# A change to a kernel

A Trainium2 kernel in raw Bass. Each change is traced through the code before it is run; then its result is given, and at the end why.

## The inputs

From the reference program:

~~~python
kernel_name = 'mk_rec_standalone_d1_rec_r8_b0fd76'
_drawn_inputs = setup_inputs
def setup_inputs(seed: int=0):
    np.random.seed(seed)
    _w = jnp.asarray
    def _rec_inputs():
        import jax
        import jax.numpy as jnp
        _rk = jax.random.key(seed)
        r_x = -0.000104943 + 0.999951 * jax.random.normal(jax.random.fold_in(_rk, 1), (512, 64, 768), jnp.float32)
        r_D = jax.random.randint(jax.random.fold_in(_rk, 2), (512,), 0, 4, jnp.int32)
        return (r_x, r_D)
    r_x, r_D = _rec_inputs()
    def _L0_rec_setup():
        import jax, jax.numpy as jnp
        import numpy as np
        B, L, DM, H, E, HD = (512, 64, 768, 4, 8, 384)
        EPS = 1e-05
        key = jax.random.key(seed)
        ks = jax.random.split(key, 10)
        s = lambda k, sh: jax.random.normal(k, sh, jnp.float32) * 0.02
        return dict(x=jax.random.normal(ks[0], (B, L, DM), jnp.float32), D=jax.random.randint(ks[1], (B,), 0, H), aw=s(ks[2], (DM,)), gW1=s(ks[3], (H, DM, HD)), gb1=jnp.zeros((H, HD), jnp.float32), gW2=s(ks[4], (H, HD, E)), gb2=jnp.zeros((H, E), jnp.float32), eW1=s(ks[5], (E, DM, DM)), eb1=jnp.zeros((E, DM), jnp.float32), bn1_g=jnp.ones((E, DM), jnp.float32), bn1_b=jnp.zeros((E, DM), jnp.float32), eW2=s(ks[6], (E, DM, HD)), eb2=jnp.zeros((E, HD), jnp.float32), bn2_g=jnp.ones((E, HD), jnp.float32), bn2_b=jnp.zeros((E, HD), jnp.float32), hW=s(ks[7], (H, HD, 2)), hb=jnp.zeros((H, 2), jnp.float32))
    _L0_rec_all = _L0_rec_setup()
    _L0_rec_in = {k: v for k, v in _L0_rec_all.items() if k in ('aw', 'gW1', 'gb1', 'gW2', 'gb2', 'eW1', 'eb1', 'bn1_g', 'bn1_b', 'eW2', 'eb2', 'bn2_g', 'bn2_b', 'hW', 'hb')}
    del _L0_rec_all
    return {'r_x': r_x, 'r_D': r_D, 'L0_rec_aw': _L0_rec_in['aw'], 'L0_rec_gW1': _L0_rec_in['gW1'], 'L0_rec_gb1': _L0_rec_in['gb1'], 'L0_rec_gW2': _L0_rec_in['gW2'], 'L0_rec_gb2': _L0_rec_in['gb2'], 'L0_rec_eW1': _L0_rec_in['eW1'], 'L0_rec_eb1': _L0_rec_in['eb1'], 'L0_rec_bn1_g': _L0_rec_in['bn1_g'], 'L0_rec_bn1_b': _L0_rec_in['bn1_b'], 'L0_rec_eW2': _L0_rec_in['eW2'], 'L0_rec_eb2': _L0_rec_in['eb2'], 'L0_rec_bn2_g': _L0_rec_in['bn2_g'], 'L0_rec_bn2_b': _L0_rec_in['bn2_b'], 'L0_rec_hW': _L0_rec_in['hW'], 'L0_rec_hb': _L0_rec_in['hb']}
def setup_inputs(seed=0):
    import zlib
    import numpy as np
    out = dict(_drawn_inputs(seed))
    spreads = {'L0_rec_gb1': (0.0, 0.8),
     'L0_rec_gb2': (0.0, 2.0),
     'L0_rec_eb1': (0.0, 0.8),
     'L0_rec_bn1_g': (1.0, 0.6),
     'L0_rec_bn1_b': (0.0, 0.8),
     'L0_rec_eb2': (0.0, 2.0),
     'L0_rec_bn2_g': (1.0, 0.6),
     'L0_rec_bn2_b': (0.0, 2.0),
     'L0_rec_hb': (0.0, 2.0)}
    factors = {'r_x': 8.0,
     'L0_rec_aw': 8.0,
     'L0_rec_gW1': 8.0,
     'L0_rec_gW2': 8.0,
     'L0_rec_eW1': 8.0,
     'L0_rec_eW2': 8.0,
     'L0_rec_hW': 2.767}
    for name, (base, spread) in spreads.items():
        noise = np.random.default_rng([zlib.crc32(name.encode()), seed]).standard_normal(out[name].shape)
        drawn = base * np.exp(spread * noise) if base else spread * noise
        out[name] = jnp.asarray(drawn.astype(out[name].dtype))
    for name, factor in factors.items():
        out[name] = (out[name] * factor).astype(out[name].dtype)
    return out
~~~

## The kernel

This version passes the check below. Parts that the changes do not touch are left out, as marked.

~~~python
from contextlib import ExitStack
import concourse.bass as bass
from concourse import mybir
F32 = mybir.dt.float32
F32R = mybir.dt.float32r
BF16 = mybir.dt.bfloat16
I32 = mybir.dt.int32
ALU = mybir.AluOpType
ACT = mybir.ActivationFunctionType
AX = mybir.AxisListType
P = 128
EPS = 1e-05
BN_SCALE = float((1.0 + EPS) ** -0.5)
CHUNK = 256
CG = 4
ROUND_TILES = 8
RING_ROUNDS = 4
BLOCK_ROUNDS = 8
RAW = 4
SPLIT = 3
AHEAD = 2
KU = 3
MT = 3
UNIT_COLS = MT * P
WIN = 30
LOW = 32
ZB = 4
BANKS = 7
IN_FLIGHT = 4
NATIVE = 3
BUSY_FROM = 12
THIRDS = 3
def rec_kernel(nc, x, D, aw, gW1, gb1, gW2, gb2, eW1, eb1, bn1_g, bn1_b, eW2, eb2, bn2_g, bn2_b, hW, hb, out):
    B, L, DM = x.shape
    H, _, HD = gW1.shape
    E = eW1.shape[0]
    KT = DM // P
    HT = HD // P
    NCH = B // CHUNK
    CB = CHUNK // P
    NBLK = B // P
    ROUNDS = NBLK * BLOCK_ROUNDS
# ... lines 43 to 47 left out
    with ExitStack() as ctx:
        def sb(name, shape, dt=F32):
            return ctx.enter_context(nc.sbuf_tensor(name, shape, dt))
        def psum(name, shape):
            return ctx.enter_context(nc.psum_tensor(name, shape, F32))
        def sem(name):
            return ctx.enter_context(nc.semaphore(name))
        PANELS = []
# ... lines 56 to 63 left out
        UNITS = [(c, kind, q, half) for c, kind, q in PANELS for half in range(2)]
        SLOTS = len(UNITS)
        PANEL_AT = {p: n for n, p in enumerate(PANELS)}
        def is_native(c, q):
            return c == 0 and q < NATIVE
        def panel_of(c, kind, q):
            return PANEL_AT[(c, kind, q)]
        def unit_of(c, kind, q, half):
            return 2 * PANEL_AT[(c, kind, q)] + half
        def is_split(u):
            c, kind, q, _ = UNITS[u]
            return kind != "c" or not is_native(c, q)
        SPLITS = []
        for u in range(SLOTS):
            SPLITS.append((SPLITS[-1] if SPLITS else 0) + is_split(u))
        SPLIT_UNITS = [u for u in range(SLOTS) if is_split(u)]
        def raw_slot(u):
            return (SPLITS[u] - 1) % RAW
        def split_slot(u):
            return (SPLITS[u] - 1) % SPLIT
        def tiles(panel, m):
            return MT * panel + m + 1
        def is_wide(panel):
            c, kind, _ = PANELS[panel]
            return c == NCH - 1 and kind in "ab"
        def joined_count(panel, m):
            return MT * sum(is_wide(p) for p in range(panel)) + (m + 1) * is_wide(panel)
        def read_count(panel, m):
            return tiles(panel, m) - joined_count(panel, m)
        WIDE_FROM = MT * PANEL_AT[(NCH - 1, "a", 0)]
        def bank_of(panel, m):
            t = MT * panel + m
            return t % ZB if t < WIDE_FROM else (t - WIDE_FROM) % BANKS
        SPLIT_EXPERTS = [(c, q) for c in range(NCH) for q in range(E) if not is_native(c, q)]
        SPLIT_EXPERT_AT = {e: n for n, e in enumerate(SPLIT_EXPERTS)}
        def h1_count(c, q, panel):
            return 2 * SPLIT_EXPERT_AT[(c, q)] + panel + 1
        def before_expert(c, q):
            if q:
                return c, q - 1
            return (c - 1, E - 1) if c else None
        def h1_slot(c, q, panel):
            at = unit_of(c, "ab"[panel], q, 1) + 2
            if panel == 0 and q and not is_native(c, q - 1):
                at = max(at, unit_of(c, "c", q - 1, 0) + 2)
            return min(at, unit_of(c, "c", q, panel) - 1)
# ... lines 110 to 113 left out
        ADD_SLOT = {unit_of(c, "c", q, 1) + 2: (c, q) for c in range(NCH) for q in range(E) if (c, q) != (NCH - 1, E - 1)}
        GATE_SLOT = {unit_of(c, "c", q, (c, q) != (NCH - 1, E - 1)): (c, q) for c in range(NCH) for q in range(E)}
        def gate_at(c):
            return unit_of(c, "g", 0, 0)
        GATE_LOGITS, GATE_COPY, GATE_PICK, GATE_NORM, GATE_TURN = (
            {gate_at(c) + n: c for c in range(NCH)} for n in (2 * H, 2 * H + 1, 2 * H + 2, 2 * H + 3, 2 * H + 4))
        HEAD_SLOT = gate_at(1) + 4
        FIRST_ROUNDS = CB * BLOCK_ROUNDS
        SLOT_THIRD = THIRDS * FIRST_ROUNDS + 1
        REST_SLOTS = (3, 32, 41)
        def x_at(s):
            at = SLOT_THIRD + s - sum(rest <= s for rest in REST_SLOTS)
            return (at // THIRDS, at % THIRDS) if s not in REST_SLOTS else ((at + 1) // THIRDS, None)
        def to_score(third):
            return range(3 * third, min(3 * third + 3, ROUND_TILES))
        BLOCK_SLOT = {s: b for s in range(SLOTS) for b in range(CB, NBLK) if x_at(s) == (BLOCK_ROUNDS * (b + 1) + 1, 0)}
        assert max(BLOCK_SLOT) + 3 <= gate_at(1)
        xring = sb("xring", [P, RING_ROUNDS, CG, 2, DM + 4])
# ... lines 132 to 141 left out
        norm = sb("norm", [P, 1])
        pwin = sb("pwin", [P, ROUND_TILES, WIN + 32])
        rows = sb("rows", [P, DM])
        feat = sb("feat", [P, NCH, KT, 2, CHUNK], F32R)
        feat_hi, feat_lo = feat[:, :, :, 0, :], feat[:, :, :, 1, :]
        ident = sb("ident", [P, P])
        wraw = sb("wraw", [P, RAW, KU, UNIT_COLS])
        whi = sb("whi", [P, SPLIT, KU, UNIT_COLS], F32R)
        wlo = sb("wlo", [P, SPLIT, KU, UNIT_COLS], F32R)
        h1 = sb("h1", [P, KT, CHUNK])
        with nc.sbuf_tensor("w2raw", [P, 2, KU, UNIT_COLS], F32) as w2raw:
# ... lines 153 to 177 left out
        scale = sb("scale", [P, E * (KT + HT)])
# ... lines 179 to 190 left out
        banks = psum("banks", [P, BANKS, 512])
        z_ps, feat_ps, soft_ps = banks[:, 0:ZB, :], banks[:, ZB:ZB + 2, :], banks[:, ZB + 2, :]
# ... lines 193 to 203 left out
        x_loaded = [[sem(f"x_loaded{r}_{j}") for j in range(CG)] for r in range(RING_ROUNDS)]
        w_loaded = [sem(f"w_loaded{s}") for s in range(RAW)]
# ... lines 206 to 217 left out
        mask_ready = sem("mask_ready")
        scores_turned = sem("scores_turned")
        max_ready = sem("max_ready")
        exp_ready = sem("exp_ready")
        ones_set = sem("ones_set")
        norm_ready = sem("norm_ready")
        prob_turned = sem("prob_turned")
        pwin_ready = sem("pwin_ready")
        feat_added = sem("feat_added")
        rows_a = sem("rows_a")
        rows_b = sem("rows_b")
        feat_turned = sem("feat_turned")
        feat_hi_ready = sem("feat_hi_ready")
        feat_ready = sem("feat_ready")
        hi_ready = sem("hi_ready")
        lo_ready = sem("lo_ready")
        half_used = sem("half_used")
        z_ready = sem("z_ready")
        z_read = sem("z_read")
# ... lines 237 to 259 left out
        stored = sem("stored")
        def x_count(r):
            return 16 * (r // RING_ROUNDS + 1)
        def wait_unit_used(eng, u):
            if u % 2 == 0:
                eng.wait_ge(half_used, u // 2 + 1)
            else:
                eng.wait_ge(z_ready, tiles(u // 2, MT - 1))
        def wait_loaded(eng, u):
            _, _, q, half = UNITS[u]
            if is_split(u):
                eng.wait_ge(w_loaded[raw_slot(u)], 16 * ((SPLITS[u] - 1) // RAW + 1))
            else:
                eng.wait_ge(w2_loaded[half], 16 * (q + 1))
        N1, N2 = E * KT, E * HT
        GW2_AT = 2 * P
        HW_AT = GW2_AT + H * HT * E
        D_AT = HW_AT + H * HT * 2
        PRM_LOADS = 12
        def hidden(head, m):
            return (h1, hid_b)[head // 2][:, HT * (head % 2) + m, :]
        def turned_feat(b, g):
            return z_ps[:, ZB - 2 + g, 0:KU * P] if b < CB else feat_ps[:, g, 0:KU * P]
        block = ctx.enter_context(nc.Block())
        @block.sync
        def _(sp):
            def load_round(r):
                if r == FIRST_ROUNDS:
                    for u in range(AHEAD):
                        sp.wait_ge(w_loaded[u], 16)
                if r >= RING_ROUNDS:
                    sp.wait_ge(feat_added, r + 1 - RING_ROUNDS)
                for j in range(CG):
                    rr, jj = divmod(r * CG + j - IN_FLIGHT, CG)
                    if rr >= 0:
                        sp.wait_ge(x_loaded[rr % RING_ROUNDS][jj], x_count(rr))
                    b, rb = divmod(r, BLOCK_ROUNDS)
                    sp.dma_start(x_in[:, r % RING_ROUNDS, j, :, :],
                                 x_v[b, rb, :, j, :, :]).then_inc(x_loaded[r % RING_ROUNDS][j], 16)
            for r in range(ROUNDS):
                load_round(r)
            sp.wait_ge(out_ready, NCH)
            sp.dma_start(out.rearrange("(b p) c -> p b c", p=P), out_sb[:, :, :]).then_inc(stored, 16)
            sp.wait_ge(stored, 16)
        @block.gpsimd
        def _(pool):
            nc.gpsimd.memset(ident[:, :], 0.0).then_inc(ident_zero, 1)
            pool.wait_ge(ident_zero, 1)
            nc.gpsimd.affine_select(out=ident[:, :], in_=ident[:, :], compare_op=ALU.not_equal, fill=1.0,
                                    base=0, pattern=[[-1, P]], channel_multiplier=1).then_inc(ident_ready, 1)
            pool.wait_ge(zeroed, 1)
            pool.wait_ge(scored, 2)
            for a, at, src in ((0, 0, eb1), (0, N1, bn1_g), (0, 2 * N1, eb2), (1, 0, bn1_b), (1, N1, bn2_g),
                               (1, N1 + N2, bn2_b), (1, N1 + 2 * N2, gb1)):
                src = src.rearrange("e (m p) -> (e m) p", p=P)
                pool.dma_start(prm_rows[at:at + src.shape[0], a, :], src).then_inc(prm_loaded, 16)
            pool.dma_start(D_i.bitcast(I32), D.rearrange("(b p) -> b p", p=P)).then_inc(prm_loaded, 16)
            pool.dma_start(gW2_rows, gW2.rearrange("h (m p) e -> (h m) (p e)", p=P)).then_inc(prm_loaded, 16)
            pool.dma_start(hW_rows, hW.rearrange("h (m p) c -> (h m) (p c)", p=P)).then_inc(prm_loaded, 16)
            pool.dma_start(gb2_bc[:, :, :], gb2.partition_broadcast(P)).then_inc(prm_loaded, 16)
            pool.dma_start(hb_bc[:, :, :], hb.partition_broadcast(P)).then_inc(prm_loaded, 16)
            for u in range(SLOTS):
                c, kind, q, half = UNITS[u]
                if u in (0, 2):
                    r = FIRST_ROUNDS - 1
                    pool.wait_ge(x_loaded[r % RING_ROUNDS][CG - 2 if u == 0 else CG - 1], x_count(r))
                ks = slice(KU * half, KU * half + KU)
                if kind == "g":
                    src = gW1_v[q, :, ks, :]
                elif kind == "c":
                    src = eW2_v[q, :, ks, :]
                else:
                    cols = UNIT_COLS * (kind == "b")
                    src = eW1_v[q, :, ks, cols:cols + UNIT_COLS]
                if is_split(u):
                    if SPLITS[u] > RAW:
                        pool.wait_ge(lo_ready, SPLITS[u] - RAW)
                    pool.dma_start(wraw[:, raw_slot(u), :, :], src).then_inc(w_loaded[raw_slot(u)], 16)
                else:
                    if q == 0:
                        pool.wait_ge(logits_ready, 1)
                    else:
                        wait_unit_used(pool, unit_of(c, "c", q - 1, half))
                    pool.dma_start(w2raw[:, half, :, :], src).then_inc(w2_loaded[half], 16)
        @block.scalar
        def _(act):
            act.dma_start(aw_row, aw.rearrange("(o d) -> o d", o=1)).then_inc(aw_loaded, 16)
            def split_hi(u):
                if u >= SLOTS or not is_split(u):
                    return
                wait_loaded(act, u)
                if SPLITS[u] > SPLIT:
                    wait_unit_used(act, SPLIT_UNITS[SPLITS[u] - 1 - SPLIT])
                nc.scalar.activation(whi[:, split_slot(u), :, :], wraw[:, raw_slot(u), :, :],
                                     ACT.Copy).then_inc(hi_ready, 1)
            def sum_rows(r, ts):
                for t in ts:
                    j, i = divmod(t, 2)
                    if i == 0:
                        act.wait_ge(x_loaded[r % RING_ROUNDS][j], x_count(r))
                    at = r * ROUND_TILES + t
                    if at >= 2:
                        act.wait_ge(summed, at - 1)
                    if t == 0 and r >= 2:
                        act.wait_ge(mask_ready, r - 1)
                    nc.scalar.activation(copy_out[:, t % 2, :], x_in[:, r % RING_ROUNDS, j, i, :], ACT.Copy,
                                         accum_out=rowsum[:, r % 2, t:t + 1]).then_inc(summed, 1)
            def softmax_exp(r):
                act.wait_ge(max_ready, r + 1)
                for h in range(2):
                    last = nc.scalar.activation(prob[0:ROUND_TILES, h, :], soft_ps[0:ROUND_TILES, L * h:L * h + L], ACT.Exp,
                                                bias=neg_max[:, r % 2, h:h + 1])
                last.then_inc(exp_ready, 1)
            def place_probs(r):
                act.wait_ge(prob_turned, r + 1)
                if r:
                    act.wait_ge(feat_added, r)
                for h in range(2):
                    p = slice(L * h, L * h + L)
                    last = nc.scalar.activation(pwin[p, :, WIN + h], soft_ps[p, P:P + ROUND_TILES], ACT.Copy)
                last.then_inc(pwin_ready, 1)
            def copy_rows(b):
                act.wait_ge(norm_ready, b + 1)
                nc.scalar.activation(rows[:, 0:DM // 2], feat_ps[:, 0, 0:DM // 2], ACT.Copy,
                                     scale=norm[:, :]).then_inc(rows_a, 1)
            def features_hi(b, g):
                act.wait_ge(feat_turned, 2 * b + g + 1)
                c, j = divmod(b, CB)
                nc.scalar.activation(feat_hi[:, c, KU * g:KU * g + KU, P * j:P * j + P],
                                     turned_feat(b, g).rearrange("p (k n) -> p k n", k=KU),
                                     ACT.Copy).then_inc(feat_hi_ready, 1)
            def read_tile(panel, m, dest, col, scaled):
                act.wait_ge(z_ready, tiles(panel, m))
                if is_wide(panel):
                    nc.scalar.activation(dest, banks[:, bank_of(panel, m), CHUNK:2 * CHUNK], ACT.Identity,
                                         bias=bias[:, col:col + 1], scale=scale[:, col:col + 1]).then_inc(part_ready, 1)
                    return
                src = banks[:, bank_of(panel, m), 0:CHUNK]
                if scaled:
                    ins = nc.scalar.activation(dest, src, ACT.Relu, bias=bias[:, col:col + 1], scale=scale[:, col:col + 1])
                else:
                    ins = nc.scalar.activation(dest, src, ACT.Relu, bias=bias[:, col:col + 1])
                ins.then_inc(z_read, 1)
            def read_h1(c, q, half, ms):
                panel = panel_of(c, "ab"[half], q)
                before = before_expert(c, q)
                if ms[0] == 0 and (q == 0 or before is not None):
                    if q == 0:
                        act.wait_ge(logits_ready, c + 1)
                    elif is_native(*before):
                        wait_unit_used(act, unit_of(before[0], "c", before[1], half))
                    else:
                        act.wait_ge(h1_ready, h1_count(*before, half))
                for m in ms:
                    t = MT * half + m
                    read_tile(panel, m, h1[:, t, :], KT * q + t, True)
            def h1_hi_out(c, q, half):
                panel = panel_of(c, "ab"[half], q)
                n = SPLIT_EXPERT_AT[(c, q)]
                if q == 0:
                    act.wait_ge(logits_ready, c + 1)
                else:
                    wait_unit_used(act, unit_of(c, "c", q - 1, half))
                act.wait_ge(joined, joined_count(panel, MT - 1))
                ks = slice(KU * half, KU * half + KU)
                nc.scalar.activation(h1_hi[:, ks, :], h1[:, ks, :], ACT.Relu).then_inc(h1_hi_ready, 1)
            def read_h2(c, q, ms):
                if ms[0] == 0:
                    if q:
                        act.wait_ge(rep_added, E * c + q)
                    elif c:
                        act.wait_ge(rep_added, E * c)
                    else:
                        act.wait_ge(params_ready, 1)
                for m in ms:
                    read_tile(panel_of(c, "c", q), m, h2[:, m, :], N1 + HT * q + m, True)
            def read_gate(c, head, ms):
                if ms[0] == 0 and head % 2 == 0:
                    if not c:
                        act.wait_ge(params_ready, 1)
                    elif head == 0:
                        act.wait_ge(h1_ready, h1_count(c - 1, E - 1, 1))
                    else:
                        wait_unit_used(act, unit_of(c - 1, "c", E - 1, 1))
                for m in ms:
                    read_tile(panel_of(c, "g", head), m, hidden(head, m), N1 + N2 + HT * head + m, False)
            def read_panel(u, ms):
                c, kind, q, half = UNITS[u]
                if half == 0:
                    return
                if kind == "g":
                    read_gate(c, q, ms)
                elif kind == "c":
                    read_h2(c, q, ms)
                else:
                    read_h1(c, q, "ab".index(kind), ms)
            def gate_exp(c):
                act.wait_ge(gmax_ready, c + 1)
                for b in range(CB):
                    last = nc.scalar.activation(gexp[:, b, :], gl[:, b, :], ACT.Exp, bias=gmax[:, b:b + 1],
                                                accum_out=gsum[:, b:b + 1])
                last.then_inc(gexp_ready, 1)
            def head_exp(c):
                act.wait_ge(omax_ready, c + 1)
                for b in range(CB):
                    last = nc.scalar.activation(oexp[:, b, :], ol[:, b, :], ACT.Exp, bias=omax[:, b:b + 1],
                                                accum_out=osum[:, b:b + 1])
                last.then_inc(oexp_ready, 1)
            act.wait_ge(aw_spread, 2)
            nc.scalar.activation(aw_bc[:, DM // 2:DM], z_ps[:, 1, 0:DM // 2], ACT.Copy).then_inc(aw_copied_act, 1)
            for r in range(FIRST_ROUNDS):
                at = 3 if r == FIRST_ROUNDS - 1 else 4
# ... lines 472 to 475 left out
                if r:
                    place_probs(r - 1)
                sum_rows(r, range(at + 1, at + 2))
                if r == BLOCK_ROUNDS + 1:
                    copy_rows(0)
                sum_rows(r, range(at + 2, ROUND_TILES))
                if r == BLOCK_ROUNDS + 1:
                    for g in range(2):
                        features_hi(0, g)
            softmax_exp(FIRST_ROUNDS - 1)
            split_hi(0)
            place_probs(FIRST_ROUNDS - 1)
            split_hi(1)
            copy_rows(1)
            sum_rows(FIRST_ROUNDS, to_score(0)[:1])
            for g in range(2):
                features_hi(1, g)
            sum_rows(FIRST_ROUNDS, to_score(0)[1:])
            for s in range(SLOTS):
                r, third = x_at(s)
                if s - 1 in BLOCK_SLOT:
                    copy_rows(BLOCK_SLOT[s - 1])
                if r <= ROUNDS:
                    split_hi(s + AHEAD)
# ... lines 500 to 524 left out
        def _(dve):
            links = [0]
            def link(ins):
                links[0] += 1
                ins.then_inc(link_dve, 1)
                dve.wait_ge(link_dve, links[0])
# ... lines 531 to 540 left out
            def split_lo(u):
                if u >= SLOTS or not is_split(u):
                    return
                dve.wait_ge(hi_ready, SPLITS[u])
                nc.vector.tensor_tensor(wlo[:, split_slot(u), :, :], wraw[:, raw_slot(u), :, :],
                                        whi[:, split_slot(u), :, :].bitcast(F32), ALU.subtract).then_inc(lo_ready, 1)
            def score_tiles(r, ts):
                for t in ts:
                    j, i = divmod(t, 2)
                    if i == 0:
                        dve.wait_ge(x_loaded[r % RING_ROUNDS][j], x_count(r))
                    at = r * ROUND_TILES + t
                    if at >= 2:
                        dve.wait_ge(scored, at - 1)
                    nc.vector.tensor_tensor_reduce(
                        out=prod_out[:, t % 2, :], in0=x_in[:, r % RING_ROUNDS, j, i, :], in1=aw_bc[:, :], scale=1.0,
                        scalar=0.0, op0=ALU.mult, op1=ALU.add, accum_out=score[:, r % 2, t:t + 1]).then_inc(scored, 1)
            def mask_scores(r):
                dve.wait_ge(summed, (r + 1) * ROUND_TILES)
                nc.vector.tensor_scalar(penalty[:, :], rowsum[:, r % 2, :], 0.0, -3e38, ALU.is_equal,
                                        ALU.mult).then_inc(pen_ready, 1)
                dve.wait_ge(pen_ready, r + 1)
                dve.wait_ge(scored, (r + 1) * ROUND_TILES)
                nc.vector.scalar_tensor_tensor(out=masked[:, r % 2, :], in0=penalty[:, :], scalar=3.0,
                                               in1=score[:, r % 2, :], op0=ALU.mult, op1=ALU.add).then_inc(mask_ready, 1)
            def softmax_max(r):
                dve.wait_ge(scores_turned, r + 1)
                nc.vector.tensor_reduce(neg_max[:, r % 2, :],
                                        soft_ps[0:ROUND_TILES, 0:P].rearrange("t (h l) -> t h l", h=2),
                                        AX.X, ALU.max, negate=True).then_inc(max_ready, 1)
            def copy_rows(b):
                dve.wait_ge(feat_added, (b + 1) * BLOCK_ROUNDS)
                if b:
                    dve.wait_ge(rows_a, b)
                nc.vector.reciprocal(norm[:, :], feat_ps[:, 1, DM // 2:DM // 2 + 1]).then_inc(norm_ready, 1)
                dve.wait_ge(norm_ready, b + 1)
                nc.vector.tensor_scalar(rows[:, DM // 2:DM], feat_ps[:, 1, 0:DM // 2], norm[:, :], None,
                                        ALU.mult).then_inc(rows_b, 1)
            def features_lo(b, g):
                dve.wait_ge(feat_hi_ready, 2 * b + g + 1)
                c, j = divmod(b, CB)
                ks = slice(KU * g, KU * g + KU)
                nc.vector.tensor_tensor(feat_lo[:, c, ks, P * j:P * j + P],
                                        turned_feat(b, g).rearrange("p (k n) -> p k n", k=KU),
                                        feat_hi[:, c, ks, P * j:P * j + P].bitcast(F32),
                                        ALU.subtract).then_inc(feat_ready, 1)
            def join_parts(u):
                c, kind, q, half = UNITS[u]
                panel = u // 2
                for m in range(MT):
                    t = MT * "ab".index(kind) + m
                    dve.wait_ge(part_ready, joined_count(panel, m))
                    nc.vector.scalar_tensor_tensor(out=h1[:, t, :], in0=banks[:, bank_of(panel, m), 0:CHUNK],
                                                   scalar=scale[:, KT * q + t:KT * q + t + 1], in1=h1[:, t, :],
                                                   op0=ALU.mult, op1=ALU.add).then_inc(joined, 1)
            def split_joined(c, q, half):
                if q == 0:
                    dve.wait_ge(logits_ready, c + 1)
                else:
                    wait_unit_used(dve, unit_of(c, "c", q - 1, half))
                dve.wait_ge(joined, joined_count(panel_of(c, "ab"[half], q), MT - 1))
                dve.wait_ge(h1_hi_ready, h1_count(c, q, half))
                ks = slice(KU * half, KU * half + KU)
                nc.vector.scalar_tensor_tensor(out=h1_lo[:, ks, :], in0=h1[:, ks, :], scalar=0.0,
                                               in1=h1_hi[:, ks, :].bitcast(F32), op0=ALU.max,
                                               op1=ALU.subtract).then_inc(h1_ready, 1)
# ... lines 607 to 650 left out
            def head_pick(c):
                dve.wait_ge(out_logits, c + 1)
                for b in range(CB):
                    last = nc.vector.tensor_tensor(osel[:, b, :, :], out_ps[b].rearrange("p (h c) -> p h c", c=2),
                                                   hb_bc[:, :, :], ALU.add)
                link(last)
                link(nc.vector.tensor_tensor(osel[:, :, :, :], osel[:, :, :, :],
                                             head_is[:, CB * c:CB * c + CB, :].unsqueeze(3).to_broadcast([P, CB, H, 2]),
                                             ALU.mult))
                link(nc.vector.tensor_reduce(ol[:, :, :], osel[:, :, :, :].rearrange("p b h c -> p b c h"), AX.X, ALU.add))
                nc.vector.tensor_reduce(omax[:, :], ol[:, :, :], AX.X, ALU.max, negate=True).then_inc(omax_ready, 1)
            def head_norm(c):
                dve.wait_ge(oexp_ready, c + 1)
                link(nc.vector.reciprocal(orec[:, :], osum[:, :]))
                nc.vector.tensor_tensor(out_sb[:, CB * c:CB * c + CB, :], oexp[:, :, :],
                                        orec[:, :].unsqueeze(2).to_broadcast([P, CB, 2]),
                                        ALU.mult).then_inc(out_ready, 1)
            def gate_copy(c):
                dve.wait_ge(logits_ready, c + 1)
                for h in range(H):
                    rows_h = slice(32 * h, 32 * h + E)
                    last = nc.vector.tensor_copy(glogit[rows_h, :], logit_ps[rows_h, :])
                last.then_inc(gl_ready, 1)
            def gate_pick(c):
                dve.wait_ge(gl_turned, c + 1)
                for b in range(CB):
                    turned_b = turn_ps[:, P * b:P * b + P].rearrange("p (h e) -> p h e", h=H)
                    link(nc.vector.tensor_tensor(gsel[:, b, :, :], turned_b[:, :, 0:E], gb2_bc[:, :, :], ALU.add))
                    link(nc.vector.tensor_tensor(gsel[:, b, :, :], gsel[:, b, :, :],
                                                 head_is[:, CB * c + b, :].unsqueeze(2).to_broadcast([P, H, E]),
                                                 ALU.mult))
                    link(nc.vector.tensor_reduce(gl[:, b, :], gsel[:, b, :, :].rearrange("p h e -> p e h"),
                                                 AX.X, ALU.add))
                nc.vector.tensor_reduce(gmax[:, :], gl[:, :, :], AX.X, ALU.max, negate=True).then_inc(gmax_ready, 1)
            def gate_norm(c):
                dve.wait_ge(gexp_ready, c + 1)
                link(nc.vector.reciprocal(grec[:, :], gsum[:, :]))
                nc.vector.tensor_tensor(gate[:, :, :], gexp[:, :, :],
                                        grec[:, :].unsqueeze(2).to_broadcast([P, CB, E]),
                                        ALU.mult).then_inc(gate_ready, 1)
            def gate_set(c):
                dve.wait_ge(gate_turned, c + 1)
                if c:
                    dve.wait_ge(gate_bc_ready, E * c)
                nc.vector.tensor_copy(gateT[0:E, :], turn_ps[0:E, 0:CHUNK]).then_inc(gateT_hi_ready, 1)
                dve.wait_ge(gateT_hi_ready, c + 1)
                nc.vector.tensor_tensor(gateT[LOW:LOW + E, :], turn_ps[0:E, 0:CHUNK], gateT[0:E, :].bitcast(F32),
                                        ALU.subtract).then_inc(gateT_ready, 1)
            def copy_head_params():
                dve.wait_ge(prm_turned, 1)
                nc.vector.tensor_copy(gW2_sb[:, :, :],
                                      turn_ps[:, GW2_AT:HW_AT].rearrange("p (e r) -> p r e", e=E))
                nc.vector.tensor_copy(hW_sb[:, :, :], turn_ps[:, HW_AT:D_AT].rearrange("p (c r) -> p r c", c=2))
                for h in range(H):
                    nc.vector.tensor_scalar(head_is[:, :, h], turn_ps[:, D_AT:D_AT + NBLK], float(h), None,
                                            ALU.is_equal)
            def set_params():
                nc.vector.tensor_copy(prm[:, 0, 0:2 * N1 + N2], turn_ps[:, 0:2 * N1 + N2])
                nc.vector.tensor_copy(prm[:, 1, 0:N1 + 2 * N2 + H * HT],
                                      turn_ps[:, P:P + N1 + 2 * N2 + H * HT]).then_inc(prm_read, 1)
                dve.wait_ge(prm_read, 1)
                nc.vector.tensor_scalar(scale[:, 0:N1], prm[:, 0, N1:2 * N1], BN_SCALE, None, ALU.mult)
                link(nc.vector.tensor_scalar(scale[:, N1:N1 + N2], prm[:, 1, N1:N1 + N2], BN_SCALE, None, ALU.mult))
                nc.vector.tensor_tensor(bias[:, 0:N1], prm[:, 0, 0:N1], scale[:, 0:N1], ALU.mult)
                link(nc.vector.tensor_tensor(bias[:, N1:N1 + N2], prm[:, 0, 2 * N1:2 * N1 + N2], scale[:, N1:N1 + N2],
                                             ALU.mult))
                nc.vector.tensor_tensor(bias[:, 0:N1], bias[:, 0:N1], prm[:, 1, 0:N1], ALU.add)
                nc.vector.tensor_tensor(bias[:, N1:N1 + N2], bias[:, N1:N1 + N2],
                                        prm[:, 1, N1 + N2:N1 + 2 * N2], ALU.add)
                nc.vector.tensor_copy(bias[:, N1 + N2:N1 + N2 + H * HT],
                                      prm[:, 1, N1 + 2 * N2:N1 + 2 * N2 + H * HT]).then_inc(params_ready, 1)
            dve.wait_ge(aw_spread, 1)
            nc.vector.tensor_copy(aw_bc[:, 0:DM // 2], z_ps[:, 0, 0:DM // 2]).then_inc(aw_copied_dve, 1)
            dve.wait_ge(aw_copied_dve, 1)
            dve.wait_ge(aw_copied_act, 1)
# ... lines 726 to 738 left out
                    copy_rows(0)
                score_tiles(r, range(5, ROUND_TILES))
                if r == BLOCK_ROUNDS + 2:
                    dve.wait_ge(prm_loaded, 16 * PRM_LOADS)
                    nc.vector.tensor_copy(D_f, D_i.bitcast(I32)).then_inc(D_ready, 1)
            mask_scores(FIRST_ROUNDS - 1)
            softmax_max(FIRST_ROUNDS - 1)
            copy_head_params()
            set_params()
            split_lo(0)
            split_lo(1)
            copy_rows(1)
            score_tiles(FIRST_ROUNDS, to_score(0)[:1])
            for g in range(2):
                features_lo(1, g)
            score_tiles(FIRST_ROUNDS, to_score(0)[1:])
            for s in range(SLOTS):
                r, third = x_at(s)
                if s and (s - 1) % 2 and is_wide((s - 1) // 2):
                    join_parts(s - 1)
                if s in GATE_COPY:
                    gate_copy(GATE_COPY[s])
# ... lines 761 to 792 left out
        def _(pe):
            def products(psum_tile, w_hi, w_lo, a_hi, a_lo, first, last):
                nc.tensor.matmul(psum_tile, w_hi, a_hi, start=first, stop=False)
                nc.tensor.matmul(psum_tile, w_hi, a_lo, start=False, stop=False)
                return nc.tensor.matmul(psum_tile, w_lo, a_hi, start=False, stop=last)
            def wide_products(bank, w_hi, w_lo, a, first, last):
                both = a.rearrange("p a n -> p (a n)")
                if first:
                    nc.tensor.matmul(bank, w_hi, both, start=True, stop=False)
                    return nc.tensor.matmul(bank[:, 0:CHUNK], w_lo, a[:, 0, :], start=False, stop=False)
                nc.tensor.matmul(bank[:, 0:CHUNK], w_lo, a[:, 0, :], start=False, stop=False)
                return nc.tensor.matmul(bank, w_hi, both, start=False, stop=last)
            def wait_bank(panel, m):
                t = MT * panel + m
                if t < WIDE_FROM + ZB:
                    if t >= ZB:
                        pe.wait_ge(z_read, tiles(*divmod(t - ZB, MT)))
                elif t < WIDE_FROM + BANKS:
                    pe.wait_ge(omax_ready, NCH - 1)
                elif is_wide((t - BANKS) // MT):
                    pe.wait_ge(joined, joined_count(*divmod(t - BANKS, MT)))
                else:
                    pe.wait_ge(z_read, read_count(*divmod(t - BANKS, MT)))
            def unit(u):
                c, kind, q, half = UNITS[u]
                panel = u // 2
                if is_split(u):
                    pe.wait_ge(lo_ready, SPLITS[u])
                    if kind == "c":
                        pe.wait_ge(h1_ready, h1_count(c, q, half))
                        a_hi, a_lo = h1_hi, h1_lo
                    else:
                        a_hi, a_lo = feat_hi[:, c, :, :], feat_lo[:, c, :, :]
                    slot = split_slot(u)
                else:
                    wait_loaded(pe, u)
                for m in range(MT):
                    bank = banks[:, bank_of(panel, m), :]
                    z = bank[:, 0:CHUNK]
                    cols = slice(P * m, P * m + P)
                    if half == 0:
                        wait_bank(panel, m)
                    for k in range(KU):
                        kk = KU * half + k
                        if is_wide(panel):
                            last = wide_products(bank, whi[:, slot, k, cols], wlo[:, slot, k, cols], feat[:, c, kk, :, :],
                                                 kk == 0, kk == KT - 1)
                        elif is_split(u):
                            last = products(z, whi[:, slot, k, cols], wlo[:, slot, k, cols], a_hi[:, kk, :],
                                            a_lo[:, kk, :], kk == 0, kk == KT - 1)
                        else:
                            if m == 0:
                                pe.wait_ge(z_read, tiles(panel_of(c, "ab"[half], q), k))
                            last = nc.tensor.matmul(z, w2raw[:, half, k, cols], h1[:, kk, :], start=(kk == 0),
                                                    stop=(kk == KT - 1))
                    if half == 1:
                        last.then_inc(z_ready, 1)
                if half == 0:
                    last.then_inc(half_used, 1)
            def turn_scores(r):
                pe.wait_ge(mask_ready, r + 1)
                nc.tensor.transpose(soft_ps[0:ROUND_TILES, 0:P], masked[:, r % 2, :], ident[:, :]).then_inc(scores_turned, 1)
            def turn_probs(r):
                pe.wait_ge(exp_ready, r + 1)
                nc.tensor.transpose(soft_ps[:, P:2 * P], prob[:, :, :].rearrange("t h l -> t (h l)"),
                                    ident[:, :]).then_inc(prob_turned, 1)
            def add_features(r, between=None):
                pe.wait_ge(pwin_ready, r + 1)
                b, in_block = divmod(r, BLOCK_ROUNDS)
                if b and in_block == 0:
                    pe.wait_ge(rows_a, b)
                    pe.wait_ge(rows_b, b)
                    if b > CB:
                        pe.wait_ge(feat_ready, 2 * b)
                for i in range(2):
                    at = WIN - (4 * in_block + 2 * i)
                    for half in range(2):
                        if between is not None and (i, half) == (1, 1):
                            turn_scores(between)
                        for j in range(CG):
                            last = nc.tensor.matmul(feat_ps[32 * j:32 * j + 32, half, 0:DM // 2 + half],
                                                    pwin[:, 2 * j + i, at:at + 32],
                                                    xring[:, r % RING_ROUNDS, j, i,
                                                          DM // 2 * half:DM // 2 * (half + 1) + half],
                                                    start=(in_block == 0 and i == 0),
                                                    stop=(in_block == BLOCK_ROUNDS - 1 and i == 1),
                                                    tile_position=(0, 32 * j))
                last.then_inc(feat_added, 1)
            def turn_features(b):
                pe.wait_ge(rows_a, b + 1)
                pe.wait_ge(rows_b, b + 1)
                for g in range(2):
                    for k in range(KU):
                        last = nc.tensor.transpose(turned_feat(b, g)[:, P * k:P * k + P], rows[:, KU * g + k:DM:KT],
                                                   ident[:, :])
                    last.then_inc(feat_turned, 1)
            def gate_broadcast(c, q):
                n = E * c + q
                pe.wait_ge(gateT_ready, c + 1)
                if n:
                    pe.wait_ge(gated_ready, n)
                nc.tensor.matmul(gate_bc, sel[:, q:q + 1].to_broadcast([P, P]), gateT[:, :], start=True, stop=True).then_inc(gate_bc_ready, 1)
            def gate_logits(c):
                pe.wait_ge(z_read, read_count(panel_of(c, "g", H - 1), MT - 1))
                if c:
                    pe.wait_ge(gated_ready, E * c)
                for m in range(HT):
                    for head in range(H):
                        last = nc.tensor.matmul(logit_ps[32 * head:32 * head + E, :], gW2_sb[:, HT * head + m, :],
                                                hidden(head, m), start=(m == 0), stop=(m == HT - 1),
                                                tile_position=(0, 32 * head))
                last.then_inc(logits_ready, 1)
            def head_logits(c):
                pe.wait_ge(feat_ready, 2 * NBLK)
                if c:
                    pe.wait_ge(joined, joined_count(panel_of(c, "b", E - 1), MT - 1))
                if c == 0:
                    pe.wait_ge(rep_added, E)
# ... lines 911 to 924 left out
            def turn_gate_logits(c):
                pe.wait_ge(gl_ready, c + 1)
                for b in range(CB):
                    last = nc.tensor.transpose(turn_ps[:, P * b:P * b + P], glogit[:, P * b:P * b + P], ident[:, :])
                last.then_inc(gl_turned, 1)
            def turn_gate(c):
                pe.wait_ge(gate_ready, c + 1)
                for b in range(CB):
                    last = nc.tensor.transpose(turn_ps[0:E, P * b:P * b + P], gate[:, b, :], ident[:, :])
                last.then_inc(gate_turned, 1)
            def turn_params():
                pe.wait_ge(prm_loaded, 16 * PRM_LOADS)
                pe.wait_ge(D_ready, 1)
                for a, n in ((0, 2 * N1 + N2), (1, N1 + 2 * N2 + H * HT)):
                    nc.tensor.transpose(turn_ps[:, P * a:P * a + n], prm_rows[0:n, a, :], ident[0:n, 0:n])
                n = H * HT
                for src, cols, at in ((gW2_rows, E, GW2_AT), (hW_rows, 2, HW_AT)):
                    for e in range(cols):
                        nc.tensor.transpose(turn_ps[:, at + n * e:at + n * e + n], src[:, e::cols], ident[0:n, 0:n])
                last = nc.tensor.transpose(turn_ps[:, D_AT:D_AT + NBLK], D_f, ident[0:NBLK, 0:NBLK])
                last.then_inc(prm_turned, 1)
            def keep_busy(n):
                pe.wait_ge(aw_copied_act, 1)
                for _ in range(n):
                    nc.tensor.matmul(z_ps[:, 1, 0:P], sel[:, 0:1].to_broadcast([P, P]), sel[:, 0:1].to_broadcast([P, P]),
                                     start=True, stop=True)
# ... lines 951 to 958 left out
            turn_scores(0)
            for r in range(FIRST_ROUNDS):
                if FIRST_ROUNDS - 1 > r >= BUSY_FROM:
                    keep_busy(7)
                turn_probs(r)
                if r >= BUSY_FROM:
                    keep_busy(5)
                if r == BLOCK_ROUNDS:
                    turn_features(0)
                add_features(r, r + 1 if r + 2 < FIRST_ROUNDS else None)
                if r + 2 == FIRST_ROUNDS:
                    keep_busy(8)
                    turn_scores(r + 1)
                    keep_busy(6)
                if r == BLOCK_ROUNDS + 2:
                    turn_params()
            keep_busy(6)
            turn_features(1)
            keep_busy(6)
            for s in range(SLOTS):
                r, third = x_at(s)
                for c in range(NCH):
                    if s - gate_at(c) in (0, 1):
                        pe.wait_ge(feat_ready, 2 * CB * (c + 1) - 1 + s - gate_at(c))
                unit(s)
                if s in GATE_LOGITS:
                    gate_logits(GATE_LOGITS[s])
                if s in GATE_COPY:
                    turn_gate_logits(GATE_COPY[s])
                if s in GATE_TURN:
                    turn_gate(GATE_TURN[s])
                if s == HEAD_SLOT:
                    head_logits(0)
                if s in GATE_SLOT:
# ... lines 993 to 1002 left out
_INS = ["r_x", "r_D"] + ["L0_rec_" + n for n in ("aw", "gW1", "gb1", "gW2", "gb2", "eW1", "eb1", "bn1_g", "bn1_b",
                                                 "eW2", "eb2", "bn2_g", "bn2_b", "hW", "hb")]
_OUTS = [((512, 2), "float32")]
def kernel(**inputs):
# ... lines 1007 to 1012 left out
    for name in _INS:
        a = _np.ascontiguousarray(inputs[name])
        arrays[f"in_{name}_dram"] = a
        args.append(nc.dram_tensor(f"in_{name}_dram", a.shape, _mybir.dt.from_np(a.dtype), kind="ExternalInput").ap())
    for i, (shape, dtype) in enumerate(_OUTS):
        dt = _mybir.dt.from_np(_np.dtype(dtype))
        args.append(nc.dram_tensor(f"out_{i}_dram", shape, dt, kind="ExternalOutput").ap())
# ... lines 1020 to 1023 left out
~~~

## The check

Each version is built for the chip and then run in the instruction-level simulator with its race detector on. The run must end, and the outputs must be finite and agree with the reference within bounds. A version can fail by a data race, a semaphore race, a deadlock, NaN or inf, wrong values, a read of memory that it has not written, or a refusal by the build. The simulator fills memory that was never written with NaN and refuses most reads of bytes that still belong to an earlier tile.

## Change 1, to the kernel above

~~~diff
--- before.py
+++ after.py
@@ -224,6 +224,7 @@
         prob_turned = sem("prob_turned")
         pwin_ready = sem("pwin_ready")
         feat_added = sem("feat_added")
+        last_half_added = sem("last_half_added")
         rows_a = sem("rows_a")
         rows_b = sem("rows_b")
         feat_turned = sem("feat_turned")
@@ -284,12 +285,12 @@
         @block.sync
         def _(sp):
             def load_round(r):
-                if r == FIRST_ROUNDS:
-                    for u in range(AHEAD):
-                        sp.wait_ge(w_loaded[u], 16)
                 if r >= RING_ROUNDS:
                     sp.wait_ge(feat_added, r + 1 - RING_ROUNDS)
                 for j in range(CG):
+                    if (r, j) == (FIRST_ROUNDS, CG // 2):
+                        for u in range(AHEAD):
+                            sp.wait_ge(w_loaded[u], 16)
                     rr, jj = divmod(r * CG + j - IN_FLIGHT, CG)
                     if rr >= 0:
                         sp.wait_ge(x_loaded[rr % RING_ROUNDS][jj], x_count(rr))
@@ -322,7 +323,7 @@
                 c, kind, q, half = UNITS[u]
                 if u in (0, 2):
                     r = FIRST_ROUNDS - 1
-                    pool.wait_ge(x_loaded[r % RING_ROUNDS][CG - 2 if u == 0 else CG - 1], x_count(r))
+                    pool.wait_ge(x_loaded[r % RING_ROUNDS][1 if u == 0 else CG - 1], x_count(r))
                 ks = slice(KU * half, KU * half + KU)
                 if kind == "g":
                     src = gW1_v[q, :, ks, :]
@@ -382,6 +383,11 @@
                 act.wait_ge(norm_ready, b + 1)
                 nc.scalar.activation(rows[:, 0:DM // 2], feat_ps[:, 0, 0:DM // 2], ACT.Copy,
                                      scale=norm[:, :]).then_inc(rows_a, 1)
+            def copy_last_rows():
+                act.wait_ge(norm_ready, CB)
+                act.wait_ge(feat_added, FIRST_ROUNDS)
+                nc.scalar.activation(rows[:, 0:DM // 4], feat_ps[:, 0, 0:DM // 4], ACT.Copy,
+                                     scale=norm[:, :]).then_inc(rows_a, 1)
             def features_hi(b, g):
                 act.wait_ge(feat_turned, 2 * b + g + 1)
                 c, j = divmod(b, CB)
@@ -482,12 +488,12 @@
                 if r == BLOCK_ROUNDS + 1:
                     for g in range(2):
                         features_hi(0, g)
+            sum_rows(FIRST_ROUNDS, to_score(0)[:1])
             softmax_exp(FIRST_ROUNDS - 1)
+            place_probs(FIRST_ROUNDS - 1)
             split_hi(0)
-            place_probs(FIRST_ROUNDS - 1)
             split_hi(1)
-            copy_rows(1)
-            sum_rows(FIRST_ROUNDS, to_score(0)[:1])
+            copy_last_rows()
             for g in range(2):
                 features_hi(1, g)
             sum_rows(FIRST_ROUNDS, to_score(0)[1:])
@@ -575,6 +581,15 @@
                 nc.vector.reciprocal(norm[:, :], feat_ps[:, 1, DM // 2:DM // 2 + 1]).then_inc(norm_ready, 1)
                 dve.wait_ge(norm_ready, b + 1)
                 nc.vector.tensor_scalar(rows[:, DM // 2:DM], feat_ps[:, 1, 0:DM // 2], norm[:, :], None,
+                                        ALU.mult).then_inc(rows_b, 1)
+            def copy_last_rows():
+                dve.wait_ge(last_half_added, 1)
+                dve.wait_ge(rows_a, CB - 1)
+                nc.vector.reciprocal(norm[:, :], feat_ps[:, 1, DM // 2:DM // 2 + 1]).then_inc(norm_ready, 1)
+                dve.wait_ge(norm_ready, CB)
+                nc.vector.tensor_scalar(rows[:, DM // 2:DM], feat_ps[:, 1, 0:DM // 2], norm[:, :], None, ALU.mult)
+                dve.wait_ge(feat_added, FIRST_ROUNDS)
+                nc.vector.tensor_scalar(rows[:, DM // 4:DM // 2], feat_ps[:, 0, DM // 4:DM // 2], norm[:, :], None,
                                         ALU.mult).then_inc(rows_b, 1)
             def features_lo(b, g):
                 dve.wait_ge(feat_hi_ready, 2 * b + g + 1)
@@ -745,10 +760,10 @@
             softmax_max(FIRST_ROUNDS - 1)
             copy_head_params()
             set_params()
+            score_tiles(FIRST_ROUNDS, to_score(0)[:1])
             split_lo(0)
+            copy_last_rows()
             split_lo(1)
-            copy_rows(1)
-            score_tiles(FIRST_ROUNDS, to_score(0)[:1])
             for g in range(2):
                 features_lo(1, g)
             score_tiles(FIRST_ROUNDS, to_score(0)[1:])
@@ -849,6 +864,21 @@
                         last.then_inc(z_ready, 1)
                 if half == 0:
                     last.then_inc(half_used, 1)
+            def first_unit():
+                pe.wait_ge(lo_ready, SPLITS[0])
+                pe.wait_ge(feat_hi_ready, 2 * CB - 1)
+                a_hi, a_lo = feat_hi[:, 0, :, :], feat_lo[:, 0, :, :]
+                for m in range(MT):
+                    z = banks[:, bank_of(0, m), 0:CHUNK]
+                    cols = slice(P * m, P * m + P)
+                    for k in range(KU):
+                        nc.tensor.matmul(z, whi[:, split_slot(0), k, cols], a_hi[:, k, :], start=(k == 0), stop=False)
+                        nc.tensor.matmul(z, wlo[:, split_slot(0), k, cols], a_hi[:, k, :], start=False, stop=False)
+                    if m == 0:
+                        pe.wait_ge(feat_ready, 2 * CB - 1)
+                    for k in range(KU):
+                        last = nc.tensor.matmul(z, whi[:, split_slot(0), k, cols], a_lo[:, k, :], start=False, stop=False)
+                last.then_inc(half_used, 1)
             def turn_scores(r):
                 pe.wait_ge(mask_ready, r + 1)
                 nc.tensor.transpose(soft_ps[0:ROUND_TILES, 0:P], masked[:, r % 2, :], ident[:, :]).then_inc(scores_turned, 1)
@@ -878,6 +908,18 @@
                                                     stop=(in_block == BLOCK_ROUNDS - 1 and i == 1),
                                                     tile_position=(0, 32 * j))
                 last.then_inc(feat_added, 1)
+            def add_last_features(r):
+                pe.wait_ge(pwin_ready, r + 1)
+                for half in (1, 0):
+                    for i in range(2):
+                        at = WIN - (4 * (BLOCK_ROUNDS - 1) + 2 * i)
+                        for j in range(CG):
+                            last = nc.tensor.matmul(feat_ps[32 * j:32 * j + 32, half, 0:DM // 2 + half],
+                                                    pwin[:, 2 * j + i, at:at + 32],
+                                                    xring[:, r % RING_ROUNDS, j, i,
+                                                          DM // 2 * half:DM // 2 * (half + 1) + half],
+                                                    start=False, stop=(i == 1), tile_position=(0, 32 * j))
+                    last.then_inc(last_half_added if half else feat_added, 1)
             def turn_features(b):
                 pe.wait_ge(rows_a, b + 1)
                 pe.wait_ge(rows_b, b + 1)
@@ -965,22 +1007,28 @@
                     keep_busy(5)
                 if r == BLOCK_ROUNDS:
                     turn_features(0)
-                add_features(r, r + 1 if r + 2 < FIRST_ROUNDS else None)
+                if r + 1 < FIRST_ROUNDS:
+                    add_features(r, r + 1 if r + 2 < FIRST_ROUNDS else None)
+                else:
+                    add_last_features(r)
                 if r + 2 == FIRST_ROUNDS:
                     keep_busy(8)
                     turn_scores(r + 1)
                     keep_busy(6)
                 if r == BLOCK_ROUNDS + 2:
                     turn_params()
-            keep_busy(6)
+            keep_busy(3)
             turn_features(1)
-            keep_busy(6)
+            keep_busy(3)
             for s in range(SLOTS):
                 r, third = x_at(s)
                 for c in range(NCH):
-                    if s - gate_at(c) in (0, 1):
+                    if s and s - gate_at(c) in (0, 1):
                         pe.wait_ge(feat_ready, 2 * CB * (c + 1) - 1 + s - gate_at(c))
-                unit(s)
+                if s:
+                    unit(s)
+                else:
+                    first_unit()
                 if s in GATE_LOGITS:
                     gate_logits(GATE_LOGITS[s])
                 if s in GATE_COPY:
~~~

### Trace

1. Hunks in the diff's order.
 - Adds semaphore `last_half_added`.
 - SP: the `w_loaded` wait moves from the start of round 16 to its j=2.
 - Pool: the unit 0 load waits for j=1 of round 15 instead of j=2.
 - ACT: adds `copy_last_rows`, writing rows[0:192] from `feat_ps` half 0.
 - ACT tail: round 16's tile 0 sum goes first, and `place_probs(15)` precedes `split_hi(0)`.
 - DVE: adds `copy_last_rows`, writing rows[384:768] from half 1 and rows[192:384] from half 0.
 - DVE tail: tile 0's score, `split_lo(0)`, the copy, then `split_lo(1)`.
 - PE: adds `first_unit` for s=0 and `add_last_features` for r=15, with fewer `keep_busy` matmuls.

2. Constants: B=512, so CB=2, NBLK=4, FIRST_ROUNDS=16, ROUNDS=32, KT=6 and DM=768. `z_ps` is banks 0-3, `feat_ps` halves are banks 4 and 5, and `soft_ps` is bank 6.

3. SP and Pool: can the moved wait close a cycle? Round 16 first waits `feat_added >= 13`, issues j=0 and j=1, then waits `w_loaded[0]` and `w_loaded[1]` at 16. Pool issues units 0 and 1 after `x_loaded[3][1] >= 64`, which is round 15, j=1, already issued by SP. Neither unit has SPLITS above RAW=4. No cycle exists. The next DMA on w_loaded[0] is unit 4, held by `lo_ready >= 1`, which follows the first load. So 16 can only come from unit 0.

4. ACT runs `sum_rows(16, [0])` before `softmax_exp(15)`. It needs x_loaded[0][0] >= 80, `summed >= 127` and `mask_ready >= 15`. The load is j=0, which SP issues before its weight wait, and feat_added 13 does not depend on softmax 15. Loop rounds supply summed 128 and mask 15. The rowsum slot is 16%2=0, last read by `mask_scores(14)`, which mask_ready 15 covers. `mask_scores(15)` reads slot 1 and waits for 128, already issued ahead. No stall and no overwrite.

5. DVE's early `score_tiles(16, [0])` needs the same load. Its output score[:,0,0] was last read by `mask_scores(14)`, earlier on the DVE queue and completed before mask_ready 15. DVE had already issued `softmax_max(15)`, so ACT's exponent is not blocked by it.

6. The last round on PE. `add_last_features(15)` waits `pwin_ready >= 16`. With in_block 7, at = 30-28-2i = 2 and 0, the same windows as `add_features` uses. All starts are False, as in the replaced call, and the skipped branch was only for in_block 0. Half 1 runs i=0,1 over j=0..3 and increments `last_half_added`; half 0 then increments `feat_added` to 16. Every x tile and both halves are covered once. Each bank gets stop at i=1.

7. Does DVE read bank 5 too early? It waits `last_half_added >= 1`, carried by half 1's last matmul. The Trainium skill's TensorE page says matmuls start and end in program order, so the earlier column tiles have finished. PE is then writing bank 4 while DVE reads bank 5, which are separate banks.

8. Overwrites of norm and rows. Norm was read by ACT's `copy_rows(0)`; `dve.wait_ge(rows_a, CB - 1)` covers that. Rows was read by `turn_features(0)`, issued on PE at r=8, before the matmul that raises last_half_added. ACT wrote rows[192:384] for block 0, also ordered by rows_a. The new writes are 0:192, 192:384 and 384:768, leaving no column out. DVE waits norm_ready 2 between the reciprocal and its use; ACT waits for 2 as well, then feat_added 16.

9. Counts afterwards: rows_a, rows_b and norm_ready each reach 2. The first DVE `tensor_scalar` carries no increment, but rows_b rides a later instruction on the FIFO DVE queue. `turn_features(1)` waits both at 2. `add_features(16)` waits both at 2 before clearing feat_ps, so both reads of half 0 finish. `copy_rows(2)` waits feat_added 24 and rows_a 2. The counts agree.

10. Do ACT and DVE meet in bank 4? After feat_added 16, ACT reads columns 0:192 and DVE 192:384, with no wait between them. The bytes are disjoint and both are reads, so no value or byte race arises. The Trainium skill's PSUM page nevertheless says that two engines reading one bank and quadrant together raise a collision on the chip. Timing can bring them close: ACT may be waiting on feat_added while DVE is doing the half 1 multiply. Whether the simulator counts two reads as a bank conflict is not shown. This remains an open risk, not a certain failure.

11. Tail progress. The chain is DVE softmax_max(15), ACT exp, PE turn_probs, ACT place_probs, PE add_last, DVE half 1. On the other side, ACT split_hi(0) feeds DVE split_lo(0), which precedes the DVE copy. ACT split_hi(1) needs only unit 1's load. Then norm_ready releases ACT's copy, both release turn_features(1), and features_hi/lo follow. DVE's split_lo(1) needs hi_ready 2, which ACT issues before its copy. No wait points backwards.

12. `first_unit` replaces unit(0). The printed gate_at(0) definition depends on PANELS, which is left out; unit 0 being the first gate panel fits read_gate and the s=0 wait. It waits lo_ready 1 and feat_hi_ready 3. Three high markers cover block 0 wholly and block 1's k=0..2, which includes all that half 0 uses.

13. Banks in first_unit: m=0 writes bank 0, m=1 bank 1, m=2 bank 2. Bank 2 holds turned_feat(1,0), still being read by features_lo(1,0) while m=0's high products run. `pe.wait_ge(feat_ready, 2 * CB - 1)` sits inside m=0 and therefore before m=2's first matmul. Bank 3 is untouched until t=3, in unit 2, after s=1 waits feat_ready 4. The earlier keep_busy writes to bank 1 are PE's own.

14. Products in first_unit: per m, k=0 starts the group, then hi·hi and lo·hi for three k, then three hi·lo. These are the same nine products as `products`, in another order. Unit 1 continues with kk=3..5, start False, and stops at 5. half_used gets one increment after m=2, preserving `wait_unit_used`; z_ready remains for unit 1. The F32R operands keep their dtype.

15. Remaining places. `s and s - gate_at(c) in (0, 1)` skips only s=0, whose waits first_unit holds itself. Reduced keep_busy changes no data. place_probs(15) still waits prob_turned 16 and feat_added 15. The hidden loop lines decide nothing new here.

16. Forecast: values, counts and waits all close. The riskiest new access by bytes is bank 2 in first_unit, closed by its feat_ready wait. The remaining doubt is ACT and DVE reading bank 4 together, which would fail only if the detector flags read pairs. A pass is the likelier result.

Verdict before the run: it passes the check (chance of passing: 71 in 100).

### Result

The version failed with a data race.

~~~text
PsumBankConflict: PSUM bank conflict (core 0): Activation READ(banks) and the earlier DVE READ(banks) both use PSUM bank 4, partitions 0-31, and nothing orders them: the earlier instruction is DVE instruction #339 and engine Activation is only synchronized with DVE instructions through #337.
Prior Instruction I-2750 : DVE TensorScalarPtr wait:S[feat_added]>=16 out=[dt.float32@rows_set+192:[[768, 128], [1, 192]]] in=[dt.float32@banks_set+2240:[[3584, 128], [1, 192]], dt.float32@norm_set:[[1, 128], [1, 1]]] op0=AluOpType.mult reverse0=False op1=AluOpType.bypass reverse1=False apply_transpose=False is_tensor_scalar_addr=False is_scalar_tensor_tensor=False is_tensor_tensor_scan=False negate_second_output=False  update:S[rows_b]++1
Current Instruction I-1044 : ACT Activation wait:S[feat_added]>=16 out=[dt.float32@rows_set:[[768, 128], [1, 192]]] in=[dt.float32@banks_set+2048:[[3584, 128], [1, 192]], 0, dt.float32@norm_set:[[1, 128], [1, 1]], 0] func=ActivationFunctionType.Copy  update:S[rows_a]++1
~~~

## Trying a fix

Step 10 found this fault. In bank 4, Activation's 192 columns at +2048 meet DVE instruction #339's at +2240; `norm_ready` orders Activation only through #337. DVE must wait for `rows_a` at `CB`, leaving Activation free during the half 1 multiply.

~~~diff
--- before.py
+++ after.py
@@ -590,4 +590,5 @@
                 nc.vector.tensor_scalar(rows[:, DM // 2:DM], feat_ps[:, 1, 0:DM // 2], norm[:, :], None, ALU.mult)
                 dve.wait_ge(feat_added, FIRST_ROUNDS)
+                dve.wait_ge(rows_a, CB)
                 nc.vector.tensor_scalar(rows[:, DM // 4:DM // 2], feat_ps[:, 0, DM // 4:DM // 2], norm[:, :], None,
                                         ALU.mult).then_inc(rows_b, 1)
~~~

The second `rows_a` increment rides Activation's read of bank 4, so DVE's read there now follows it. Activation needs `norm_ready` 2, already raised, and `feat_added` 16, so no cycle forms. The third `rows_a` increment needs a later `norm_ready` from DVE, so the count is safe. Bank 2 is guarded by `feat_ready` 3. The remaining risk is a fault in left-out lines that the first stop hid. Chance of passing: 88 in 100.

The patched version passed the check.

The run confirms that the added `rows_a` wait clears the conflict with no new fault; the patched version was not run on a chip. The patch cures the fault and keeps the column split, but gives up the overlap of the two engines' half 0 reads. DVE's `feat_added` wait before that read is now redundant, because ACT waits for the same count before the read that raises `rows_a`.

## Why change 1 failed

The deciding rule is in the Trainium skill's PSUM page: two engines may not access one bank and quadrant at once, disjoint columns and two reads included. Before the change, `copy_rows` gave half 0 to ACT alone and half 1 to DVE alone, so this pair did not exist. On a chip, if the reads overlap, that page reports error 1004 and mostly wrong data for colliding reads. This kernel on a chip: not run.

The trace in hindsight. Step 10 found the pair, the bank and the missing wait, and cited the page that forbids it. It then discounted it: "Whether the simulator counts two reads as a bank conflict is not shown." The check's failure list names a data race, and the result reports this unordered bank conflict as one.

Step 10's "no value or byte race arises" was false for values on a chip where the reads overlap: the page says that colliding reads mostly get wrong data, disjoint columns included. Its "not a certain failure" turned on timing and on that doubt, while an unordered pair of reads is enough for the detector. Step 16 carried this into a pass, and its "values, counts and waits all close" was false: no wait ordered the two reads of bank 4.

The half-1-first order of step 7 and the bank 2 guard of step 13 hold, and the patched version keeps both.

To carry over. When a change lets two engines access one PSUM bank in the same quadrant, check for a wait, or a chain of waits, that orders the two instructions; disjoint columns and read-only access do not excuse the pair, and a shared wait on the producer does not order them.
